# A change to a kernel

A Trainium2 kernel in raw Bass. Each change is traced through the code before it is run; then its result is given, and at the end why.

## The inputs

The reference program's inputs, by name, type and shape:

~~~text
L0_attn_x: float32 [2, 1024, 128]
L0_attn_Wq: float32 [128, 1024]
L0_attn_bq: float32 [1024]
L0_attn_Wkv: float32 [128, 256]
L0_attn_bkv: float32 [256]
L0_attn_Wo: float32 [1024, 128]
L0_ffn_router_w: float32 [128, 14]
L0_ffn_w1: float32 [14, 128, 256]
L0_ffn_b1: float32 [14, 256]
L0_ffn_w2: float32 [14, 256, 128]
L0_ffn_b2: float32 [14, 128]
L1_attn_W_in: float32 [128, 512]
L1_attn_W_delta: float32 [256, 256]
L1_attn_b_delta: float32 [256]
L1_attn_W_B: float32 [256, 16]
L1_attn_W_C: float32 [256, 16]
L1_attn_A_log: float32 [256, 16]
L1_attn_D_param: float32 [256]
L1_attn_W_out: float32 [256, 128]
L1_ffn_gate_w: float32 [8, 128]
L1_ffn_w1: float32 [8, 512, 128]
L1_ffn_w2: float32 [8, 128, 512]
~~~

## The kernel

This version passes the check below. Parts that the changes do not touch are left out, as marked.

~~~python
from contextlib import ExitStack
import numpy as np
import concourse.bass as bass
from concourse import mybir
ALU = mybir.AluOpType
ACT = mybir.ActivationFunctionType
F32 = mybir.dt.float32
BF16 = mybir.dt.bfloat16
F32R = mybir.dt.float32r
I32 = mybir.dt.int32
U32 = mybir.dt.uint32
AX_X = mybir.AxisListType.X
P = 128
B, T, D = 2, 1024, 128
NT = B * T // P
TB = T // P
BANK = 512
HEADS = 8
EPS = 1e-5
SCALE = float(D) ** -0.5
# ... lines 21 to 25 left out
MOE = [(14, 1, 2), (8, 2, 4), (8, 2, 4)]
ROWS = [(0, NT), (0, TB), (TB, NT)]
# ... lines 28 to 31 left out
LATE = 12
PAIRS_BESIDE = [2, 2, 1] * (LATE // 3)
assert AHEAD + sum(PAIRS_BESIDE) == 2 * PAIRS
W_ROW = [2 * f * P + (2 + D if m == 0 else 0) for m, (_, _, f) in enumerate(MOE)]
def small_constants():
    k, m = np.arange(P)[:, None], np.arange(P)[None, :]
    parts = {
# ... lines 39 to 43 left out
        "first": np.broadcast_to(np.arange(max(TILES))[None, :] * P, (P, max(TILES))),
# ... lines 45 to 52 left out
def positions():
    pos = np.arange(T, dtype=np.float32)[:, None]
    step = np.exp(np.float32(-np.log(10000.0)) * np.arange(0, D, 2, dtype=np.float32) / np.float32(D))
    angle = pos * step.astype(np.float32)[None, :]
    pe = np.zeros((T, D), np.float32)
# ... lines 58 to 60 left out
def build(nc, A, out, scratch):
    _, WHERE = small_constants()
    with ExitStack() as ctx:
        def sb(name, shape, dt=F32):
            return ctx.enter_context(nc.sbuf_tensor(name, shape, dt))
        def sem(name):
            return ctx.enter_context(nc.semaphore(name))
# ... lines 68 to 70 left out
        X = sb("X", [P, NT, D])
        XN = sb("XN", [P, NT, D])
        XNT = sb("XNT", [P, B * T])
        CST = sb("CST", [P, sum(b - a for a, b in list(WHERE.values())[-1:]) + list(WHERE.values())[-1][0]])
# ... lines 75 to 82 left out
        stats = sb("stats", [P, NT, 6])
        mv = sb("mv", [P, NT, 2])
        lnt = sb("lnt", [P, 6, NT])
        EM = 14
        span = [t1 - t0 for t0, t1 in ROWS]
        lg = sb("lg", [P, NT * EM])
        oh = sb("oh", [P, 3, NT * EM])
        ohb = sb("ohb", [P, NT * EM], BF16)
        rt = sb("rt", [P, 5, NT * EM])
        seg = [sb(f"seg{m}", [P, span[m] * MOE[m][0]]) for m in range(2)]
        seg.append(seg[1])
        rs1 = sb("rs1", [P, 12, NT])
# ... lines 95 to 97 left out
        wsel = [sb(f"wsel{m}", [P, MOE[m][1], span[m]]) for m in range(3)]
        slot = [sb(f"slot{m}", [P, MOE[m][1], span[m]], U32) for m in range(3)]
        eid = [sb("eid0", [P, TILES[0]], I32), sb("eid1", [P, 2 * TILES[1]], I32)]
        GA = sb("GA", [P, NT, D])
        w_in = sb("w_in", [P, 4 * D])
        w_dl = sb("w_dl", [P, 2, 2 * D])
# ... lines 104 to 108 left out
        w_out = sb("w_out", [P, 2, D])
# ... lines 110 to 112 left out
        rsum = sb("rsum", [P, TB])
        rinv = sb("rinv", [P, TB])
        KB = 256
        HEAD_END, MOE_END, END = 53 * KB, 90 * KB, 133 * KB
# ... lines 117 to 124 left out
        def room(at, shape, dt=F32):
            n = int(np.prod(shape))
            a = ROOM[:, at:at + n]
            if dt != F32:
                a = a.bitcast(dt)
            if len(shape) == 2:
                a = a.rearrange("p (a b) -> p a b", a=shape[0])
            return a
        peT = room(0, [T])
        wkv = room(4 * KB, [2 * D])
        wq = room(5 * KB, [2, D])
        wo = room(6 * KB, [HEADS, D])
        V = room(10 * KB, [TB, D])
        QF = room(14 * KB, [BANK])
        PR = room(16 * KB, [2, T])
        OT = room(24 * KB, [2, BANK])
# ... lines 141 to 149 stand in the diff
        MX = room(moe_at, [8, D])
        MXT = room(moe_at + 4 * KB, [8, P])
        MH = room(moe_at + 8 * KB, [8, P])
        MY = room(moe_at + 12 * KB, [8, D])
        W4 = (mw0[:, 0:4, :], mw0[:, 4:8, :], more_w, more_w2)
        X4 = (MX[:, 0:4, :], MX[:, 4:8, :], more_x, more_x2)
        BS = room(HEAD_END, [2, T])
        CS = room(HEAD_END + 8 * KB, [2, T])
        DL0 = room(HEAD_END + 16 * KB, [2, T])
        DU0 = room(HEAD_END + 24 * KB, [2, T])
        YA0 = room(HEAD_END + 32 * KB, [2, T])
        SR0 = room(HEAD_END + 40 * KB, [2, T])
        DA = room(HEAD_END + 48 * KB, [2, T])
        HS0 = room(HEAD_END + 56 * KB, [T])
        DB = room(HEAD_END + 60 * KB, [T])
        HC = room(HEAD_END + 64 * KB, [2, T])
        pickb = room(HEAD_END + 72 * KB, [16 * P]).bitcast(BF16).rearrange("p (r m) -> p r m", m=P)
        second_w = room(0, [8, 4 * P])
        UT1 = room(16 * KB, [2, T])
        SR1 = room(24 * KB, [2, T])
        DL1 = room(32 * KB, [2, T])
        DU1 = room(40 * KB, [2, T])
        mw1 = LATER[:, 2 * T:4 * T].rearrange("p (i n) -> p i n", i=4)
        MH1 = K1.rearrange("p (i n) -> p i n", n=P)
        MX1 = Q1[:, 0:BANK].rearrange("p (i n) -> p i n", n=D)
        c_half = Q1[:, BANK:T]
        MXT1 = room(51 * KB, [4, P])
        MY1 = room(49 * KB, [4, D])
        HS = DU0
        YA1 = DL0
        OW = GA[:, 0:8, :]
        chunks = lambda ap: ap.rearrange("p (c t) -> p c t", c=2)
        UTb, SRb, DLb, DUb, YAb = (BS, UT1), (SR0, SR1), (DL0, DL1), (DU0, DU1), (YA0, YA1)
        S1b = (DA, chunks(GA[:].rearrange("p t d -> p (t d)")))
        S2b = (room(HEAD_END + 56 * KB, [2, T]), chunks(XNT[:]))
        S3b = (HC, HC)
        R3 = zero[:].bitcast(BF16)
        G1b = (XNT[:].rearrange("p (t d) -> p t d", d=D), GA[:])
# ... lines 188 to 227 left out
        s_ex = sem("probs_ready")
        s_tc = sem("probs_transposed")
        s_ed = sem("probsT_ready")
        s_pv = sem("head_out_in_psum")
# ... lines 232 to 246 left out
        s_mr = sem("first_tile_result_in_psum")
        s_myp = [sem(f"expert_out_in_psum{m}") for m in range(2)]
        s_my = [sem(f"expert_out_ready{m}") for m in range(2)]
        s_mo = [[sem(f"expert_out_stored{m}{i}") for i in range(2)] for m in range(2)]
        s_g0 = [sem(f"first_rows_gathered{b}") for b in range(B)]
        s_g1 = [sem(f"second_rows_gathered{q}") for q in range(4)]
        s_gu = sem("gathered_added")
        s_gw = sem("gathered_weighted")
        s_up = sem("inner_in_psum")
        s_ue2 = sem("inner_ready")
        s_dp = sem("delta_in_psum")
        s_da1 = sem("delta_abs_ready")
        s_dr = sem("delta_psum_read")
# ... lines 260 to 291 left out
        ys = scratch["rows_out"]
        bcd = scratch["bc_rows"]
        moe_rows = [TILES[0], 2 * TILES[1]]
        zero_fills = sum(-(-n * D // BANK) for n in moe_rows)
# ... lines 296 to 308 left out
        FIRST = HEADS + 2
# ... lines 310 to 312 left out
        first_pair = [AHEAD + sum(PAIRS_BESIDE[:n]) for n in range(LATE)]
        block = ctx.enter_context(nc.Block())
        @block.sync
        def _(sp):
            def load_x(q):
                sp.dma_start(X[:, 4 * q:4 * q + 4, :],
# ... lines 319 to 327 left out
            for dst, src in ((wkv, A["Wkv"]),
                             (bk[:], A["bkv"][0:D].rearrange("(p o) -> p o", o=1)),
                             (bv, A["bkv"][D:2 * D].rearrange("(o d) -> o d", o=1).broadcast_to([P, D])),
# ... lines 331 to 342 left out
            for m in range(2):
                flat = xs[m].rearrange("(p r) d -> p (r d)", p=P)
                for c in range(0, moe_rows[m] * D, 512):
                    w = min(512, moe_rows[m] * D - c)
# ... lines 347 to 395 left out
                    spread_b_row(2 * h + 1)
                    spread_c_row(2 * h + 1)
            def first_expert_loads():
                e_n = MOE[0][0]
# ... lines 400 to 407 stand in the diff
                                 ).then_inc(s_mx[0][s], 16)
                    if not first:
                        sp.wait_ge(s_my[0], p - 3)
                    for i in range(4):
# ... lines 412 to 419 left out
            def rows(p, s):
                if not (isinstance(p, int) and p < 2):
# ... lines 422 to 424 left out
            def first_matrices(p, s):
                for i in range(2):
                    if not (isinstance(p, int) and p < 2):
# ... lines 428 to 434 left out
            def second_expert_loads():
                sp.wait_ge(s_sc[1], 16 * TB * MOE[1][1])
                sp.wait_ge(s_ex, 16 * TB)
                rows(0, 0)
                rows(1, 1)
                sp.wait_ge(s_pv, 4 * HEADS)
# ... lines 441 to 451 left out
                sp.wait_ge(s_sc[2], 16 * TB * MOE[2][1])
# ... lines 453 to 461 left out
            for q in range(4):
                sp.wait_ge(*((s_gu, NT + 2 * (q + 1)) if q < 2 else (s_oe, q + 1)))
                sp.dma_start(ov[:, 4 * q:4 * q + 4, :], X[:, 4 * q:4 * q + 4, :]).then_inc(s_end, 16)
            sp.wait_ge(s_end, 64)
        @block.gpsimd
        def _(pool):
# ... lines 468 to 475 left out
            def gather(m, k, t, dst, s):
                u = t - ROWS[m][0]
                nc.gpsimd.indirect_dma_start(
                    out=dst, out_offset=None, in_=ys[0][:, :] if m == 0 else ys[1][0:m * TILES[1] * P, :],
                    in_offset=bass.IndirectOffsetOnAxis(ap=slot[m][:, k, u:u + 1], axis=0)).then_inc(s, 16)
# ... lines 481 to 484 left out
            def attention_first():
                query_low(0, 0)
                for h in range(HEADS):
# ... lines 488 to 491 left out
                    if h:
                        scatter(0, range(NT * (h - 1) // (HEADS - 1), NT * h // (HEADS - 1)))
                    if h < HEADS - 1:
                        query_low(h + 1, 0)
            def y_add(n, c):
# ... lines 497 to 501 left out
                nc.gpsimd.dma_start(YA0[:, c, :], HC[:, c, :], accum_op=ALU.add).then_inc(s_xy[c], 16)
            def x_add(g, s):
                pool.wait_ge(s_we, 2 * g + 1 + s)
                if g >= FIRST:
                    pool.wait_ge(s_xo[s], 16 * (g - FIRST + 1))
                else:
                    pool.wait_ge(s_gu, NT)
                nc.gpsimd.dma_start(X[:, TB + 4 * s:TB + 4 * s + 4, :], OW[:, 4 * s:4 * s + 4, :], accum_op=ALU.add
# ... lines 510 to 515 stand in the diff
                    n = 2 * h
                    y_add(n, 0)
                    y_add(n, 1)
                    x_add(FIRST + h - 1, 0)
                    if h == 0:
                        pool.wait_ge(s_slot, 2)
                    scatter(1, range(TB * h // heads, TB * (h + 1) // heads))
                    y_add(n + 1, 0)
                    y_add(n + 1, 1)
                    x_add(FIRST + h - 1, 1)
                for n in range(2 * heads, STATE):
                    y_add(n, 0)
                    y_add(n, 1)
            attention_first()
# ... lines 530 to 535 stand in the diff
            scatter(2, range(TB, NT))
            def quarter(n):
                pool.wait_ge(s_sn, 2 * n + 2)
                pool.wait_ge(s_ya, 2 * n)
# ... lines 540 to 545 stand in the diff
                if not first:
                    pool.wait_ge(s_ya, 2 * n + c - 1)
                nc.gpsimd.tensor_tensor(YA1[:, c, :], YA1[:, c, :], HC[:, c, :], ALU.add).then_inc(s_ya, 1)
            pool.wait_ge(s_yi, 4)
            for n in range(SHARED):
                add(n, 0, False, n == 0)
                add(n, 1, False, n == 0)
            rows = [(q, k, t) for q in range(4) for k in range(2) for t in range(4)]
            def gathers(number):
                for q, k, t in [rows.pop(0) for _ in range(number)]:
                    if k == 0 and t == 0 and q % 2 == 0:
                        for i in range(2):
# ... lines 558 to 568 stand in the diff
            def deviation(ph):
                act.wait_ge(s_var, ph + 1)
                r = slice((ph % 2) * TB, (ph % 2 + 1) * TB)
                nc.scalar.activation(lnt[:, 1, r], lnt[:, 0, r], ACT.Sqrt).then_inc(s_sd, 1)
            def take_transposed(ph):
                for q in range(2):
                    act.wait_ge(s_tp, 2 * ph + q + 1)
                    nc.scalar.copy(XNT[:, (2 * (ph % 2) + q) * BANK:(2 * (ph % 2) + q + 1) * BANK],
                                   bank(TURN_BANK[ph] + q)).then_inc(s_xnt, 1)
            def gate_exp(ph):
                act.wait_ge(s_ein, ph + 1)
                n = NT * MOE[0][0] if ph == 0 else TB
# ... lines 581 to 584 left out
            take_transposed(0)
# ... lines 586 to 589 left out
            def out_evac(s, done):
                act.wait_ge(s_pv, done)
# ... lines 592 to 600 left out
            def weigh_out(g, s):
                act.wait_ge(s_wo, 2 * g + 1 + s)
                act.wait_ge(s_ri, 2 * g + 1 + s)
                if g >= FIRST:
                    act.wait_ge(s_xo[s], 16 * (g - FIRST + 1))
# ... lines 606 to 615 left out
            def exps(g, i):
# ... lines 617 to 620 left out
                nc.scalar.activation(PR[:, s, 0:nk], sc[:, 0:nk], ACT.Exp, bias=nmax[:, i % 4:i % 4 + 1],
                                     accum_out=rsum[:, i:i + 1]).then_inc(s_ex, 1)
            def head(g, pending, follow, last=False, split=True, after={}):
                for i in range(8):
                    if isinstance(g, int) and g in (0, FIRST - 1) and i == 3:
                        gate_exp(g // HEADS)
                    if i == 5 and last:
                        act.wait_ge(s_wsc, 16 * 8)
                        nc.scalar.activation(a_sc[:], a_lg[:], ACT.Exp).then_inc(s_as, 1)
                    if i == 2 and split:
                        query_high(g, 1)
                    if i == 6 and follow and split:
                        query_high(g + 1, 0)
                    if i == 1 and pending:
                        out_evac(0, 2 * g - 1)
                    if i == 6 and pending:
                        out_evac(1, 2 * g)
                    if pending and not split and i in (3, 7):
                        weigh_out(g - 1, i // 4)
                    if i < 2 and pending:
                        keep_turned(g - 1, 6 + i)
                    if i >= 2:
                        keep_turned(g, i - 2)
                    exps(g, i)
                    if i == 1 and not split:
                        query_out(g, 1)
                    if i == 5 and follow and not split:
                        query_out(g + 1, 0)
                    for step in after.get(i, ()):
                        step()
# ... lines 651 to 653 left out
                else:
                    act.wait_ge(s_du, 1)
                nc.scalar.activation(DA[:, c, :], DL0[:, c, :], ACT.Exp, scale=a_sc[:, c, n:n + 1]).then_inc(s_xdA, 1)
            def attention_first():
# ... lines 658 to 664 stand in the diff
                keep_turned(7, 6)
                out_evac(0, 15)
                keep_turned(7, 7)
                out_evac(1, 16)
            def front():
                take_transposed(2)
# ... lines 671 to 673 left out
            def attention_second():
                query_out(HEADS, 0)
                head(HEADS, False, True, split=False)
# ... lines 677 to 682 left out
                head(FIRST - 1, False, True, split=False, after={
                    1: (lambda: skip(0),), 3: (lambda: logarithm(0),), 7: (lambda: first_decay(0, 0),)})
                for g in range(FIRST, 16):
                    n = 2 * (g - FIRST)
                    head(g, True, g < 15, split=False, after={
# ... lines 688 to 728 left out
            def tile_hidden(p, i):
                act.wait_ge(s_mhp[1], 2 * p + i + 1)
                if i == 0 and not (isinstance(p, int) and p == 0):
# ... lines 732 to 734 left out
            def expert_step(p, s, times, more=True, before=None, beside=None):
# ... lines 736 to 741 left out
                if beside:
                    beside()
                tile_hidden(p, 1)
            def inner(b, steps=range(8)):
                for k, q in zip(sorted(steps), steps):
# ... lines 747 to 773 left out
            def decay(n, c):
                if isinstance(n, int) and n == 0:
# ... lines 776 to 786 left out
            act.wait_ge(s_sc[0], 16 * NT)
# ... lines 788 to 805 left out
            take_transposed(3)
# ... lines 807 to 819 left out
            for n in range(LATE):
                if n:
                    decay(n, 0)
                for k in range(PAIRS_BESIDE[n]):
                    p = first_pair[n] + k
                    expert_step(p, p % 2, 16 * ((p - 1) // 2), p + 1 < 2 * PAIRS,
# ... lines 826 to 834 stand in the diff
                r.then_inc(s_gw, 1)
            with act.Fori(LATE, STATE - 1) as n:
                decay(n, 0)
                decay(n, 1)
            weigh_rows(0)
            weigh_rows(1)
# ... lines 841 to 847 stand in the diff
            def keep_busy(at, number):
                for _ in range(number):
                    mm(bank(at), R3[:, 0:P], R3[:, 0:BANK], start=True, stop=True)
            def transposes(ph):
                for q in range(2):
                    pe.wait_ge(s_xn, 2 * ph + q + 1)
                    for t in range(4):
                        r = nc.tensor.transpose(PS[:, TURN_BANK[ph] + q, t * P:(t + 1) * P],
                                                XN[:, TB * (ph % 2) + 4 * q + t, :], ident)
                    r.then_inc(s_tp, 1)
            def logits(ph):
# ... lines 859 to 864 left out
                for t in range(TB * (ph % 2), TB * (ph % 2) + TB):
# ... lines 866 to 869 left out
            def ranks(m):
                n = span[m] * MOE[m][0]
                at, one, other = RANK_AT[m]
                pe.wait_ge(s_ohb, m + 1)
                if m == 2:
                    pe.wait_ge(s_lgr, 3)
# ... lines 876 to 882 stand in the diff
                for q in (2 * b, 2 * b + 1):
                    mm(bank(KEY_BANK[q]), wkv[:, 0:D], XNT[:, q * BANK:(q + 1) * BANK], start=True, stop=True).then_inc(s_kp, 1)
            def values(b):
                for q in (2 * b, 2 * b + 1):
                    for t in range(4):
                        dst = PS[:, VALUE_BANK[q], t * D:(t + 1) * D]
                        r = mm(dst, XNT[:, (4 * q + t) * P:(4 * q + t + 1) * P], wkv[:, D:2 * D], start=True, stop=True)
                    r.then_inc(s_vp, 1)
# ... lines 891 to 894 left out
            def query(g, h, b, hf):
                r = mm(bank(7), wq[:, h % 2 if isinstance(h, int) else parity[0], :],
                       XNT[:, b * T + hf * BANK:b * T + (hf + 1) * BANK], start=True, stop=b == 0)
                if b:
                    if isinstance(g, int) and g == HEADS:
# ... lines 900 to 906 left out
            values(0)
            logits(0)
            pe.wait_ge(s_ke, 2)
            def three(dst, a, b_, ra, rb, first):
                mm(dst, a[0][ra], b_[0][rb], start=first, stop=False, skip_group_check=True)
                mm(dst, a[0][ra], b_[1][rb], start=False, stop=False, skip_group_check=True)
                return mm(dst, a[1][ra], b_[0][rb], start=False, stop=True, skip_group_check=True)
            def scores(g, b, i, free):
                if free:
                    pe.wait_ge(s_ex, 8 * g + i - 1)
# ... lines 917 to 919 left out
                for lo in range(0, nk, BANK):
                    hi = min(nk, lo + BANK)
                    dst = PS[:, s + lo // BANK, 0:hi - lo]
                    if b:
                        mm(dst, Q1[:, i * P:(i + 1) * P], K1[:, lo:hi], start=True, stop=False, skip_group_check=True)
                    else:
                        three(dst, (QH, QL), (KH, KL), q, (slice(None), slice(lo, hi)), True)
                mm(PS[:, s + i // 4, (i % 4) * P:(i % 4 + 1) * P], identb[:], causalb[:], start=False, stop=True,
                   skip_group_check=True).then_inc(s_qk, 1)
            def turn(g, i, first=False):
                pe.wait_ge(s_ex, 8 * g + i + 1)
                for part in range(1 if i < 4 else 2):
                    c = i if i < 4 else 4 + 2 * (i - 4) + part
                    if not (first and c < 2):
# ... lines 934 to 939 left out
            def out_part(g, b, group, part, free=True):
                if part == 0:
                    pe.wait_ge(s_ed, 12 * g + (11 if group else 4))
                    if group or not (isinstance(g, int) and g == 0):
# ... lines 944 to 948 left out
                for j in ((2 * part, 2 * part + 1) if group else (part,)):
                    lo = max(0, j - 4 * group) * P
                    r = mm(PS[:, 6, lo:BANK], V[:, j, :], PT[:, 4 * group + j, lo:BANK], start=j == 0, stop=True,
                           skip_group_check=True)
                if part == 3:
                    r.then_inc(s_pv, 1)
            def inner(b, steps=range(8)):
                for q in steps:
# ... lines 957 to 971 left out
            def head(g, b, h, s, pending, follow):
                s_query = s_qr if b else s_qe
                pe.wait_ge(s_query, 2 * g + 1)
                for i in range(8):
                    opening = isinstance(g, int) and g in (0, FIRST - 1)
                    if opening and i == (1 if b else 4):
                        pe.wait_ge(s_lgr, b + 1)
                    if opening and i == 3:
                        if not b:
                            pe.wait_ge(s_ve, 2)
                        ranks(b)
                    if i == 4:
                        pe.wait_ge(s_query, 2 * g + 2)
                    scores(g, b, i, not (isinstance(g, int) and g == 0 and i < 2))
                    if i == 1:
                        if not isinstance(g, int) or g > 1:
# ... lines 988 to 995 stand in the diff
                        pe.wait_ge(s_wq[1 - s], follow)
                        parity[0] = 1 - s
                        query(g + 1, h + 1, b, 0)
                    if i < 2 and pending:
                        turn(g - 1, 6 + i)
                    if i >= 2:
                        turn(g, i - 2, isinstance(g, int) and g == 0)
                    if i == 0 and pending:
                        out_part(g - 1, b, 0, 2)
                        out_part(g - 1, b, 0, 3)
                    if pending and 2 <= i <= 5:
                        out_part(g - 1, b, 1, i - 2)
                    if i == 2 and pending:
                        pe.wait_ge(s_qr, 2 * g + 2)
                        project(g - 1, h - 1, 0)
                    if i == 6 and pending:
                        pe.wait_ge(*((s_qr, 2 * g + 3) if follow is not None else (s_we, 2 * g - 1)))
                        project(g - 1, h - 1, 1)
                    if i >= 6:
                        out_part(g, b, 0, i - 6, not opening)
# ... lines 1016 to 1032 left out
            def attention(b, front=None):
# ... lines 1034 to 1036 left out
                head(8 * b, b, 0, 0, False, 64 * b + 16)
# ... lines 1038 to 1047 left out
                head(8 * b + 1, b, 1, 1, b == 0, 64 * b + 32)
                with pe.Fori(1, 3) as r:
                    head(8 * b + 2 * r, b, 2 * r, 0, True, 64 * b + 16 * r + 16)
                    head(8 * b + 1 + 2 * r, b, 1 + 2 * r, 1, True, 64 * b + 16 * r + 32)
                head(8 * b + 6, b, 6, 0, True, 64 * b + 64)
                g = 8 * b + 7
                head(g, b, 7, 1, True, None)
# ... lines 1055 to 1057 left out
                def values_and_rows():
                    values(1)
# ... lines 1060 to 1067 left out
            def turn_rows(p, s, times, first=False):
                pe.wait_ge(s_mx[0][s], 16 * times)
                if not first:
# ... lines 1071 to 1083 left out
            def experts_first():
                def result(p, s, first=False):
                    if not first:
# ... lines 1087 to 1106 left out
            def turn_pair(p, s, times):
                pe.wait_ge(s_mx[1][s], 16 * times)
                if not (isinstance(p, int) and p == 0):
# ... lines 1110 to 1115 left out
            def hidden_tile(p, s, i, times):
                first = isinstance(p, int) and p == 0
                if i == 0:
                    pe.wait_ge(s_mt[1], p + 1)
                    pe.wait_ge(s_mw1[s], 32 * times)
                    if not first:
# ... lines 1122 to 1126 left out
            def result_tile(p, i):
                e = expert_of(p, i)
                if i == 0:
                    if isinstance(p, int) and p == 0:
# ... lines 1131 to 1186 left out
            def spread_c(n, free=True, shared=True):
                if free:
                    pe.wait_ge(s_hc, 2 * n)
                    if shared:
                        pe.wait_ge(s_hp, n - SHARED)
                spread_row(2, n + STATE).then_inc(s_c, 1)
            def through_identity(src, c, first):
                for hf in range(2):
                    r = mm(bank(4 + 2 * c + hf), ident, src[:, c, hf * BANK:(hf + 1) * BANK], start=first, stop=True,
                           skip_group_check=True)
                return r
            def add_y(n, c, first=False):
                pe.wait_ge(s_hc, 2 * n + c + 1)
                through_identity(HC, c, first).then_inc(s_yp, 1)
            def scan_out(b):
                if b == 0:
                    pe.wait_ge(s_yt, 2)
                    pe.wait_ge(s_dr, 8)
                    pe.wait_ge(s_rkr, 3)
                for q in range(2):
                    if b:
                        pe.wait_ge(s_yt, 4 + 2 * q)
                    for t in range(4):
                        tt = 4 * q + t
                        for k in range(2):
                            r = mm(PS[:, OUT_BANK[b] + q, t * P:(t + 1) * P], SRb[b][:, k, tt * P:(tt + 1) * P], w_out[:, k, :],
                                   start=(k == 0 and not b), stop=(k == 1), skip_group_check=b > 0)
                    r.then_inc(s_op, 1)
# ... lines 1215 to 1236 left out
            scan_out(0)
# ... lines 1238 to 1243 left out
            for n in range(LATE):
# ... lines 1245 to 1252 left out
            spread_c(LATE)
            pe.wait_ge(s_my[1], 2 * PAIRS)
            def late(n, part_of_base=None):
                spread_b(n + 1)
                add_y(n, 0, n is LATE)
                spread_c(n + 1, True, False)
                add_y(n, 1, n is LATE)
                if part_of_base is not None:
                    pe.wait_ge(s_ya, 2 * LATE - 1 + part_of_base)
                    through_identity(YA1, part_of_base, False)
            late(LATE, 0)
# ... lines 1264 to 1281 stand in the diff
        def _(dve):
            count = [0]
            def link(ins):
                count[0] += 1
# ... lines 1286 to 1288 left out
            stt, cp = nc.vector.scalar_tensor_tensor, nc.vector.tensor_copy
            def batch_tiles(ph):
                return range(TB * (ph % 2), TB * (ph % 2 + 1))
            def statistics(ph):
                for t in batch_tiles(ph):
                    if ph < 2 and t % 4 == 0:
                        dve.wait_ge(s_x[t // 4], 16)
                    r = nc.vector.bn_stats(stats[:, t, :], X[:, t, :])
                link(r)
            def variance(ph):
# ... lines 1299 to 1302 left out
                ts(lnt[:, 0, r[0]:r[-1] + 1], mv[:, r[0]:r[-1] + 1, 1], EPS, None, ALU.add).then_inc(s_var, 1)
            def rows_out(ph):
                tiles = batch_tiles(ph)
                ve, sd, r0, a, r1 = (lnt[:, i, tiles[0]:tiles[-1] + 1] for i in range(5))
                dve.wait_ge(s_var, ph + 1)
                dve.wait_ge(s_sd, ph + 1)
                link(nc.vector.reciprocal(r0, sd))
                link(tt(a, r0, r0, ALU.mult))
                link(tt(a, a, ve, ALU.mult))
                link(ts(a, a, -0.5, 1.5, ALU.mult, ALU.add))
                link(tt(r1, r0, a, ALU.mult))
                if ph >= 2:
                    dve.wait_ge(s_sc[0], 16 * NT)
                for t in tiles:
                    r = ts(XN[:, t, :], X[:, t, :], mv[:, t, 0:1], lnt[:, 4, t:t + 1], ALU.subtract, ALU.mult)
                    if t % 4 == 3:
                        r.then_inc(s_xn, 1)
            def route(m):
# ... lines 1321 to 1330 left out
                for k in range(k_n):
                    src = L
                    if k:
                        link(stt(v3(rt[:, 0, 0:n]), v3(oh[:, 0, 0:n]), -KEPT, L, ALU.mult, ALU.add))
# ... lines 1335 to 1337 left out
                    link(tt(v3(rt[:, 2, 0:n]), v3(rt[:, 1, 0:n]), iota, ALU.mult))
# ... lines 1339 to 1343 left out
                else:
                    tt(ohb[:, 0:n], oh[:, 0, 0:n], oh[:, 1, 0:n], ALU.add).then_inc(s_ohb, 1)
# ... lines 1346 to 1350 left out
            def first_slots(m):
# ... lines 1352 to 1356 left out
                link(nc.vector.tensor_tensor_scan(rt[:, 3, 0:n], seg[m][:, 0:n], rt[:, 2, 0:n], 0.0, ALU.mult, ALU.add))
                total = et(rt[:, 3, 0:n])[:, :, span[m] - 1]
                link(ts(rei[:, 0, 0:e_n], total, float(P - 1), None, ALU.add))
                link(ts(rei[:, 1, 0:e_n], rei[:, 0, 0:e_n], 7, 7, ALU.logical_shift_right, ALU.logical_shift_left))
                link(cp(re1[:, 0, 0:e_n], rei[:, 1, 0:e_n]))
                link(nc.vector.tensor_tensor_scan(re1[:, 1, 0:e_n], re1[:, 3, 0:e_n], re1[:, 0, 0:e_n], 0.0, ALU.mult, ALU.add))
                link(tt(re1[:, 2, 0:e_n], re1[:, 1, 0:e_n], re1[:, 0, 0:e_n], ALU.subtract))
            def row_slots(m):
# ... lines 1365 to 1368 left out
                link(tt(v3(rt[:, 4, 0:n]), v3(tl[:, 0:n]), rt[:, 3, 0:n].rearrange("p (e t) -> p t e", t=span[m]), ALU.add))
                link(tt(v3(rt[:, 4, 0:n]), v3(rt[:, 4, 0:n]), bc(re1[:, 2, 0:e_n], 1, span[m]), ALU.add))
                for k in range(k_n):
                    link(tt(rt[:, 2, 0:n], rt[:, 4, 0:n], oh[:, k, 0:n], ALU.mult))
                    place_ = rs1[:, 7 + k, 0:span[m]]
                    link(nc.vector.tensor_reduce(place_, v3(rt[:, 2, 0:n]), AX_X, ALU.add))
                    r = ts(slot[m][:, k, :], place_, float(TILES[1] * P if m == 2 else 0), None, ALU.add)
                r.then_inc(s_slot, 1)
            def tile_experts(m):
# ... lines 1378 to 1380 left out
                link(tt(cmp, bc(re1[:, 1, 0:e_n], 1, tn), bc(cst["first"][:, 0:tn], 2, e_n), ALU.is_le))
                link(nc.vector.tensor_reduce(lg[:, 0:tn], cmp, AX_X, ALU.add))
                ts(eid[m > 0][:, tn * max(0, m - 1):tn * max(0, m - 1) + tn], lg[:, 0:tn], float(e_n - 1), None, ALU.min).then_inc(s_eid, 1)
            def pick_weights(m):
# ... lines 1385 to 1389 left out
                if k_n == 1:
                    link(nc.vector.tensor_reduce(rs[:, 4, :], v3(rt[:, 1, 0:n]), AX_X, ALU.add))
                    link(nc.vector.reciprocal(wsel[m][:, 0, :], rs[:, 4, :]))
                else:
                    link(ts(rs[:, 4, :], rs[:, 6, :], 1.0, None, ALU.add))
                    link(nc.vector.reciprocal(wsel[m][:, 0, :], rs[:, 4, :]))
                    link(tt(wsel[m][:, 1, :], wsel[m][:, 0, :], rs[:, 6, :], ALU.mult))
# ... lines 1397 to 1415 left out
            rows_out(0)
            statistics(1)
            variance(1)
            def keys(b):
                dve.wait_ge(s_wat, 16 * 6)
                for q in (2 * b, 2 * b + 1):
# ... lines 1422 to 1424 left out
                    stt(kf, bank(KEY_BANK[q]), bk[:, 0:1], peT[:, sl], ALU.add, ALU.add).then_inc(s_kf, 1)
                    if b:
                        dve.wait_ge(s_kf, q + 3)
                        ts(K1[:, sl], kf, SCALE, None, ALU.mult).then_inc(s_ke, 1)
                        continue
                    dve.wait_ge(s_kf, 2 * q + 1)
                    ts(kf, kf, SCALE, None, ALU.mult).then_inc(s_kf, 1)
# ... lines 1432 to 1436 left out
            def values(b):
                if b:
                    dve.wait_ge(s_pv, 2 * HEADS)
                for q in (2 * b, 2 * b + 1):
                    dve.wait_ge(s_vp, q + 1)
                    tt(V[:, 4 * (q % 2):4 * (q % 2) + 4, :], bank(VALUE_BANK[q]).rearrange("p (t d) -> p t d", d=D),
                       bc(bv, 1, 4), ALU.add).then_inc(s_ve, 1)
# ... lines 1444 to 1447 left out
            def q_evac(g, hf, first=False):
                dve.wait_ge(s_qp, 2 * g + hf + 1)
                if not first:
                    dve.wait_ge(s_qe, 2 * g + hf)
                stt(QF, bank(7), bq[:, bass.ds(g, 1)], peT[:, hf * BANK:(hf + 1) * BANK], ALU.add,
                    ALU.add).then_inc(s_qr, 1)
# ... lines 1454 to 1460 left out
            def inverse(g, s, earlier=True):
                dve.wait_ge(s_ex, 8 * g + 4 + 4 * s)
# ... lines 1463 to 1465 left out
            def add_out(g, s, x_prev):
# ... lines 1467 to 1470 left out
                if batch[0] and g >= FIRST:
                    dve.wait_ge(s_xo[s], 16 * (16 - FIRST))
                for t in range(4):
                    q = 4 * s + t
                    x = X[:, 8 * batch[0] + q, :]
                    r = stt(x, PS[:, 7, t * P:(t + 1) * P], rinv[:, q:q + 1], x, ALU.mult, ALU.add)
                r.then_inc(s_we, 1)
            def head(g, pending, follow, x_prev=True, beside=None, after={}):
                for i in range(8):
                    neg_max(g, i)
                    if beside and i in beside:
                        beside[i]()
                    if i == 0 and pending:
                        inverse(g - 1, 1, not isinstance(g, int) or g > 1)
                    if i == 1 and not batch[0]:
                        q_evac(g, 1)
                    if i == 3 and pending and not batch[0]:
                        add_out(g - 1, 0, x_prev)
                    if i == 4:
                        inverse(g, 0, not isinstance(g, int) or g > 0)
                    if i == 5 and follow and not batch[0]:
                        q_evac(g + 1, 0)
                    if i == 7 and pending and not batch[0]:
                        add_out(g - 1, 1, x_prev)
                    for step in after.get(i, ()):
                        step()
# ... lines 1497 to 1499 left out
            def expert_rows(p, s):
                dve.wait_ge(s_mtp[0], p + 1)
                cp(MXT[:, 4 * s:4 * s + 4, :], bank(s).rearrange("p (i n) -> p i n", n=P)).then_inc(s_mt[0], 1)
            def attention_first():
# ... lines 1504 to 1512 stand in the diff
                def pickers(r):
                    return lambda: cp(pickb[:, 8 * r:8 * r + 8, :], bc(cst["pick"][:, 8 * r:8 * r + 8], 2, P)).then_inc(s_pk, 1)
                head(7, True, False, after={1: (pickers(0),), 2: (pickers(1),), 4: (pickers(2),), 5: (pickers(3),)})
                inverse(7, 1)
                keys(1)
                values(1)
# ... lines 1519 to 1522 left out
            def first_drive(n, c):
# ... lines 1524 to 1528 left out
                tt(drive, DU0[:, c, :], BS[:, n % 2, :], ALU.mult).then_inc(s_xdb, 1)
            def first_scan(n, c):
# ... lines 1531 to 1535 left out
                nc.vector.tensor_tensor_scan(HS0, DA[:, c, :], drive, 0.0, ALU.mult, ALU.add).then_inc(s_xsn, 1)
            def first_c(n, c):
# ... lines 1538 to 1541 left out
                tt(HC[:, c, :], HS0, CS[:, n % 2, :], ALU.mult).then_inc(s_xhc, 1)
# ... lines 1543 to 1550 left out
            def attention_second():
                batch[0] = 1
                head(HEADS, False, True, after={
                    6: (lambda: combine_first(0),), 7: (lambda: statistics(2), lambda: variance(2))})
                rows_out(2)
# ... lines 1556 to 1559 left out
                link(ts(a_sc[:], a_sc[:], -1.0, None, ALU.mult))
                bc_copy()
                sizes = step_parts(0)
                head(FIRST - 1, False, True, beside=routing(1), after={
                    **{i: (part,) for i, part in zip((1, 2, 4, 5), sizes)},
                    7: (lambda: first_drive(0, 0), lambda: combine_first(1))})
                for g in range(FIRST, 16):
                    n = 2 * (g - FIRST)
                    head(g, True, g < 15, True, after={
# ... lines 1569 to 1586 left out
            def experts_first():
                def result(p, w, s, times):
# ... lines 1589 to 1591 left out
                    tt(MY[:, 4 * s:4 * s + 4, :], bank(4).rearrange("p (i n) -> p i n", n=P),
                       W4[w][:, :, 4 * P + 2:4 * P + 2 + D], ALU.add).then_inc(s_my[0], 1)
# ... lines 1594 to 1609 left out
            def combine_first(b):
                dve.wait_ge(s_g0[b], 16 * TB)
                for t in batch_tiles(b):
                    r = stt(X[:, t, :], GA[:, t, :], wsel[0][:, 0, t:t + 1], X[:, t, :], ALU.mult, ALU.add)
                    r.then_inc(s_gu, 1)
                dve.wait_ge(s_gu, TB * (b + 1))
            def combine_second():
                for q in range(2):
                    dve.wait_ge(s_gw, q + 1)
                    x = X[:, 4 * q:4 * q + 4, :]
                    for k in range(2):
                        if k:
                            dve.wait_ge(s_gu, NT + 2 * q + 1)
                        at = 8 * q + 4 * k
                        tt(x, G1b[0][:, at:at + 4, :], x, ALU.add).then_inc(s_gu, 1)
            def step_parts(b):
                w, e, ln, dl = S1b[b], S2b[b], S3b[b], DLb[b]
                def one_plus():
                    dve.wait_ge(s_da1, 5 * b + 5)
                    ts(w, e, 1.0, None, ALU.add).then_inc(s_dw, 1)
                def lost():
                    dve.wait_ge(s_dw, b + 1)
                    link(stt(e, w, 1.0, e, ALU.subtract, ALU.subtract))
# ... lines 1633 to 1635 left out
                def more():
                    dve.wait_ge(s_dl, b + 1)
                    link(tt(dl, dl, ln, ALU.add))
                def times():
# ... lines 1640 to 1642 left out
                    tt(DUb[b], dl, UTb[b], ALU.mult).then_inc(s_du, 1)
# ... lines 1644 to 1664 left out
            def state(n, free, late=False, shared=2):
                u = 2 * n
                dve.wait_ge(s_b, n + 1)
                for c in (1, 0):
# ... lines 1669 to 1672 left out
                    tt(drive, DU1[:, c, :], spread, ALU.mult).then_inc(s_db, 1)
                for c in range(2):
                    dve.wait_ge(s_dA, u + c + 1)
                    dve.wait_ge(s_db, u + 2 - c)
                    if free:
                        dve.wait_ge(s_hc, u + c - 1)
                        if c == 1 and (shared > 1 or n is LATE):
                            dve.wait_ge(s_hp, n - SHARED)
                    drive = DB if c else PS[:, 0:2, :].rearrange("p a n -> p (a n)")
                    nc.vector.tensor_tensor_scan(HS[:, c, :], DA[:, c, :], drive, 0.0, ALU.mult,
                                                 ALU.add).then_inc(s_sn, 1)
                dve.wait_ge(s_c, n + 1)
                if shared:
                    dve.wait_ge(s_cc, n + 1 - SHARED)
                for c in range(2):
                    dve.wait_ge(s_sn, u + c + 1)
                    if late:
                        dve.wait_ge(s_yp, 2 * n - 2 * LATE - 1 + c)
                    elif free:
                        dve.wait_ge(s_ya, u + c - 1)
                    w = BANK if c == 1 and shared else T
                    spread = PS[:, 2:4, :].rearrange("p a n -> p (a n)")
                    tt(HC[:, c, 0:w], HS[:, c, 0:w], spread[:, 0:w], ALU.mult).then_inc(s_hc, 1)
            def gated_first():
                dve.wait_ge(s_ue2, 8)
                for c in range(2):
                    dve.wait_ge(s_xy[c], 16 * STATE)
                    tt(SR0[:, c, :], YA0[:, c, :], SR0[:, c, :], ALU.mult).then_inc(s_yt, 1)
            def gated_second():
                for hf in range(2):
                    sl = slice(hf * BANK, (hf + 1) * BANK)
# ... lines 1704 to 1711 stand in the diff
            statistics(3)
            variance(3)
            n = STATE - 3
            first_scan(n, 0)
            first_drive(n, 1)
            first_c(n, 0)
            rows_out(3)
# ... lines 1719 to 1732 left out
            scan_out(0)
            more()
            times()
            for n in range(SHARED + 1):
                state(n, n > 0, shared=n - SHARED + 1 if n >= SHARED else 0)
            with dve.Fori(SHARED + 1, LATE) as n:
                state(n, True)
            state(LATE, True, shared=0)
            with dve.Fori(LATE + 1, STATE) as n:
                state(n, True, late=True, shared=0)
# ... lines 1743 to 1749 stand in the diff
    get = lambda n: np.asarray(inputs[n])
    by_partition = lambda a: a.reshape(-1, P).T
    cst, _ = small_constants()
    def rows_of(w):
# ... lines 1754 to 1756 left out
    w_0 = np.concatenate([rows_of(get("L0_ffn_w1")), rows_of(get("L0_ffn_w2")), b1.reshape(-1, 2, P).transpose(0, 2, 1),
                          np.broadcast_to(b2[:, None, :], (b2.shape[0], P, D))], 2)
    w_1 = np.concatenate([rows_of(get("L1_ffn_w1").transpose(0, 2, 1)), rows_of(get("L1_ffn_w2").transpose(0, 2, 1))], 2)
    data = {
        "x": get("L0_attn_x"), "Wkv": get("L0_attn_Wkv"), "bkv": get("L0_attn_bkv"), "bq": by_partition(get("L0_attn_bq")),
        "WqH": get("L0_attn_Wq").reshape(D, HEADS, D).transpose(1, 0, 2), "Wo": get("L0_attn_Wo"),
# ... lines 1763 to 1774 left out
    out = nc.dram_tensor("out_0", (B, T, D), F32, kind="ExternalOutput").ap()
    tiles = (TILES[0], 2 * TILES[1])
    scratch = {
        "rows_in": [nc.dram_tensor(f"rows_in{m}", (n * P, D), F32, kind="Internal").ap() for m, n in enumerate(tiles)],
        "rows_out": [nc.dram_tensor(f"rows_out{m}", (n * P, D), F32, kind="Internal").ap() for m, n in enumerate(tiles)],
        "bc_rows": nc.dram_tensor("bc_rows", (32, T), F32, kind="Internal").ap(),
# ... lines 1781 to 1784 left out
~~~

## The check

Each version is built for the chip and then run in the instruction-level simulator with its race detector on. The run must end, and the outputs must be finite and agree with the reference within bounds. A version can fail by a data race, a semaphore race, a deadlock, NaN or inf, wrong values, a read of memory that it has not written, or a refusal by the build. The simulator fills memory that was never written with NaN and refuses most reads of bytes that still belong to an earlier tile.

## Change 1, to the kernel above

~~~diff
--- before.py
+++ after.py
@@ -141,9 +141,9 @@
         bv = room(28 * KB, [D])
         KF = room(92 * KB, [2, BANK])
         PT = room(29 * KB, [12, BANK])
-        more_w = room(29 * KB, [4, W_ROW[0]])
-        more_w2 = room(29 * KB + 4 * W_ROW[0], [4, W_ROW[0]])
-        more_x = room(50 * KB, [4, D])
+        more_w = room(96 * KB, [4, W_ROW[0]])
+        more_w2 = room(96 * KB + 4 * W_ROW[0], [4, W_ROW[0]])
+        more_x = room(117 * KB, [4, D])
         more_x2 = room(MOE_END, [4, D])
         mw0 = room(HEAD_END, [8, W_ROW[0]])
         moe_at = MOE_END - 16 * KB
@@ -400,8 +400,6 @@
                 sp.wait_ge(s_eid, 1)
                 sp.wait_ge(s_sc[0], 16 * NT)
                 def group(p, s, first):
-                    if s == 2 and first:
-                        sp.wait_ge(s_pv, 2 * HEADS)
                     if not first:
                         sp.wait_ge(s_mtp[0], p - 3)
                     sp.dma_start(X4[s], xs[0][bass.ds(p * 4 * P, 4 * P), :].rearrange("(i p) d -> p i d", p=P)
@@ -510,6 +508,7 @@
                                     ).then_inc(s_xo[s], 16)
             def attention_second():
                 for t in range(TB, NT):
+                    pool.wait_ge(s_ex, 8 * (FIRST - 1) + t - TB + 1 if t < NT - 1 else 8 * (FIRST - 1) + TB - 2)
                     gather(0, 0, t, GA[:, t, :], s_g0[1])
                 heads = 2 * HEADS - FIRST
                 for h in range(heads):
@@ -530,6 +529,8 @@
             for i in range(2):
                 pool.wait_ge(s_mo[0][i], 16 * (QUADS // 2))
             for t in range(TB):
+                if t in (3, 5, 7):
+                    pool.wait_ge(s_ex, 8 * HEADS + t // 2)
                 gather(0, 0, t, GA[:, t, :], s_g0[0])
             attention_second()
             pool.wait_ge(s_slot, 3)
@@ -540,6 +541,8 @@
                 pool.wait_ge(s_cc, n + 1 - SHARED)
                 nc.gpsimd.tensor_tensor(HC[:, 1, BANK:T], HS[:, 1, BANK:T], c_half, ALU.mult).then_inc(s_hp, 1)
             def add(n, c, shared=True, first=False):
+                if c == 0 and shared:
+                    quarter(n)
                 if c == 1 and shared:
                     pool.wait_ge(s_hp, n + 1 - SHARED)
                 pool.wait_ge(s_hc, 2 * n + c + 1)
@@ -558,11 +561,10 @@
                             pool.wait_ge(s_mo[1][i], 16 * (PAIRS // 2) * (q // 2 + 1))
                     gather(1 + q // 2, k, 4 * q + t, G1b[q // 2][:, 8 * (q % 2) + 4 * k + t, :], s_g1[q])
             for n in range(SHARED, LATE):
-                quarter(n)
-                if n > LATE // 2 - 2:
-                    gathers(2)
                 add(n, 0)
                 add(n, 1)
+                if n > LATE // 2 - 2:
+                    gathers(1)
             gathers(len(rows))
         @block.scalar
         def _(act):
@@ -658,7 +660,7 @@
                 query_high(0, 0)
                 act.wait_ge(s_zero, 1)
                 nc.scalar.activation(lnt[:, 5, 0:1], zero[:, 0:1], ACT.Exp)
-                head(0, False, True, after={1: (lambda: take_transposed(1),)})
+                head(0, False, True, after={0: (lambda: take_transposed(1),)})
                 with act.Fori(1, 7) as g:
                     head(g, True, True)
                 head(7, True, False, True)
@@ -826,9 +828,9 @@
                                 (lambda: decay(n, 1)) if n and k == 0 else None,
                                 (lambda: copy_c(n, n > SHARED)) if n >= SHARED and k == 0 else None)
             pair_out(2 * PAIRS - 1, 1, 16 * (PAIRS - 1))
-            def weigh_rows(q):
-                act.wait_ge(s_g1[q], 16 * 8)
-                for k in range(2):
+            def weigh_rows(q, ks=(0, 1)):
+                act.wait_ge(s_g1[q], 16 * 4 * len(ks))
+                for k in ks:
                     for t in range(4):
                         row = G1b[q // 2][:, 8 * (q % 2) + 4 * k + t, :]
                         r = nc.scalar.activation(row, row, ACT.Copy, scale=wsel[1 + q // 2][:, k, 4 * (q % 2) + t:4 * (q % 2) + t + 1])
@@ -841,7 +843,7 @@
             decay(STATE - 1, 0)
             decay(STATE - 1, 1)
             weigh_rows(2)
-            weigh_rows(3)
+            weigh_rows(3, (0,))
         @block.tensor
         def _(pe):
             mm = nc.tensor.matmul
@@ -876,7 +878,7 @@
                 mm(PS[:, at, one:one + n], beforeb[:], ohb[:, 0:n], start=True, stop=True)
                 mm(PS[:, at, other:other + n], onesb[:], ohb[:, 0:n], start=True, stop=True).then_inc(s_rk, 1)
             pe.wait_ge(s_zero, 1)
-            keep_busy(0, 34)
+            keep_busy(0, 35)
             pe.wait_ge(s_cst, 16)
             def keys(b):
                 pe.wait_ge(s_xnt, 2 * b + 2)
@@ -988,8 +990,9 @@
                             pe.wait_ge(s_we, 2 * g - 2)
                         parity[0] = s
                         query(g, h, b, 1)
+                    if isinstance(g, int) and g == 0 and i == 0:
+                        transposes(1)
                     if isinstance(g, int) and g == 0 and i == 1:
-                        transposes(1)
                         logits(1)
                     if i == 5 and follow is not None:
                         pe.wait_ge(*((s_we, 2 * g - 1) if pending else (s_qr, 2 * g + 2)))
@@ -1264,18 +1267,18 @@
             late(LATE + 1, 1)
             with pe.Fori(LATE + 2, STATE - 1) as n:
                 late(n)
-            def add_rows(q):
+            def add_rows(q, ks=(0, 1)):
                 pe.wait_ge(s_gw, q + 1)
-                for k in range(2):
+                for k in ks:
                     at = 8 * (q % 2) + 4 * k
                     mm(bank(OUT_BANK[1] + q % 2), ident, GA[:, at:at + 4, :].rearrange("p t d -> p (t d)"),
-                       start=(k == 0), stop=(k == 1), skip_group_check=True)
+                       start=(k == 0), stop=(k == ks[-1]), skip_group_check=True)
             pe.wait_ge(s_sn, 2 * STATE - 1)
             add_rows(2)
             keep_busy(OUT_BANK[1] + 1, 8)
             add_y(STATE - 1, 0)
             add_y(STATE - 1, 1)
-            add_rows(3)
+            add_rows(3, (0,))
             scan_out(1)
             pe.wait_ge(s_oe, 4)
         @block.vector
@@ -1504,9 +1507,10 @@
                 batch[0] = 0
                 q_evac(0, 0, True)
                 keys_low()
+                rows_out(1)
                 steps = routing(0)
                 route_tokens = steps.pop(0)
-                head(0, False, True, beside=steps, after={1: (lambda: rows_out(1), lambda: values(0), route_tokens)})
+                head(0, False, True, beside=steps, after={1: (lambda: values(0), route_tokens)})
                 head(1, True, True, False)
                 with dve.Fori(2, 7) as gg:
                     head(gg, True, True)
@@ -1704,8 +1708,8 @@
                     for c in range(2):
                         dve.wait_ge(s_yp, 2 * (STATE - LATE) - 1 + c)
                         tt(SR1[:, c, sl], bank(4 + 2 * c + hf), SR1[:, c, sl], ALU.mult).then_inc(s_yt, 1)
-            def scan_out(b):
-                for q in range(2):
+            def scan_out(b, halves=(0, 1)):
+                for q in halves:
                     dve.wait_ge(s_op, 2 * b + q + 1)
                     x = X[:, 8 * b + 4 * q:8 * b + 4 * q + 4, :].rearrange("p t d -> p (t d)")
                     tt(x, bank(OUT_BANK[b] + q), x, ALU.add).then_inc(s_oe, 1)
@@ -1743,7 +1747,13 @@
             dve.wait_ge(s_oe, 2)
             combine_second()
             gated_second()
-            scan_out(1)
+            scan_out(1, (0,))
+            dve.wait_ge(s_g1[3], 16 * 8)
+            for t in range(12, 16):
+                r = stt(X[:, t, :], GA[:, t, :], wsel[2][:, 1, t - 8:t - 7], X[:, t, :], ALU.mult, ALU.add)
+            r.then_inc(s_gu, 1)
+            dve.wait_ge(s_gu, NT + 5)
+            scan_out(1, (1,))
 def kernel(**inputs):
     import concourse.bacc as bacc
     from concourse.bass_utils import run_bass_kernel_spmd as run
~~~

### Trace

1. The diff, in order:
   - `more_w`, `more_w2` and `more_x` move inside ROOM from 29/50 KB to 96/117 KB.
   - `sp.wait_ge(s_pv, 2 * HEADS)` is dropped from `group`.
   - The batch-1 gathers get `s_ex` waits, and so do batch-0 gathers t = 3, 5, 7.
   - `quarter(n)` moves into `add`.
   - `gathers(2)` becomes `gathers(1)` after the adds.
   - `take_transposed(1)` and `transposes(1)` move from i = 1 to i = 0.
   - `weigh_rows` takes `ks`, and q = 3 weighs only k = 0.
   - `keep_busy` goes from 34 to 35.
   - `add_rows` takes `ks`, and q = 3 adds only k = 0.
   - `rows_out(1)` moves before head 0.
   - DVE `scan_out` takes `halves`.
   - DVE weighs GA tiles 12..15 into X itself.

2. Room. `W_ROW[0]` is 2*2*128 + 2 + 128 = 642, and 4*642 = 2568 floats. The two tiles cover floats 24576 to 29712, and `more_x` starts at 117*256 = 29952. It holds 512 floats and ends at 119 KB, inside END at 133 KB. KF (92 to 96 KB) ends where `more_w` starts, and `pickb` starts at 125 KB. The range overlaps SR0 (93-101), DA (101-109), HS0 (109-113), DB (113-117) and HC (117-125). Those belong to the scan of batch 0. Its input comes from `take_transposed(2)`, from `rows_out(2)`, after `combine_first(0)`. That waits for all of `s_g0[0]`, whose gathers follow `pool.wait_ge(s_mo[0][i], 16 * (QUADS // 2))`, so the first experts are over.

3. Does dropping `s_pv >= 16` expose anything? It protected PT and V at 29 KB and above, where `more_w` used to lie. The new range does not touch PT (29 to 53 KB). Whether QH, QL, KH or KL lie at 96 KB and above stands in lines left out, so this is not settled further.

4. Pool waits. For batch 0, t = 3, 5, 7 wait for `s_ex` 65, 66, 67, that is exps(8,0..2). DVE needs `s_g0[0]` only in `combine_first(0)` after i = 6 of head 8, so no cycle forms. For batch 1, t = 8..14 wait for 73..79 and t = 15 for 78. The highest needs exps(9,6), whose `neg_max(9,6)` precedes `combine_first(1)` at i = 7. `x_add` begins at g = 10, after these gathers. No cycle here either.

5. `quarter`. The first loop calls `add(n, c, False, ...)`, so `shared` is false and no quarter runs. From n = SHARED, `add(n, 0)` runs `quarter(n)` first, as before. Its waits `s_sn >= 2n+2` and `s_ya >= 2n` come before the same add as earlier, and `add(n, 1)` finds `s_hp` raised. Closed.

6. Head 0. DVE does `rows_out(1)` before head 0, so `s_xn` reaches 4 with no need of head 0's scores. PE issues scores(0), then transposes(1). ACT does exps(0,0), then `take_transposed(1)`. `logits(1)` stays at i = 1, after the transposes. No cycle is visible. The bank of TURN_BANK[1] is in a line left out.

7. Gather count. LATE is 12, so `n > 6 - 2`, that is n > 4, gives one gather each for at most n = 5..11, seven at most. `rows` holds 4*2*4 = 32 entries in order q, k, t. The last `gathers(len(rows))` issues at least 25 of them. Quarter q = 3 is entries 24..31: k = 0 is 24..27, k = 1 is 28..31. All eight fall in that last burst.

8. Which waits stand between entries 27 and 28? The only one in `gathers` is under `if k == 0 and t == 0 and q % 2 == 0`, met by q = 0 and q = 2. For q = 3 none is met. All eight gathers end in `.then_inc(s, 16)` on the same `s_g1[3]`, so the semaphore runs from 0 to 128 with eight DMAs in flight.

9. The reader. `weigh_rows(3, (0,))` runs `act.wait_ge(s_g1[q], 16 * 4 * len(ks))`, that is `s_g1[3] >= 64`. Before the change it was 128, the full total, which only completion of all eight can give. Is 64 tied to the k = 0 gathers? The Trainium skill, "DMA: Bandwidth & Descriptors", states that two DMAs in flight on one semaphore can fill each other's count, and that DMAs on the same queue are not ordered in completion. Increments from k = 1 gathers into GA tiles 12..15 can therefore make 64 while part of GA tiles 8..11 has not landed. ACT then reads and overwrites `row` for tiles 8..11.

10. Could another wait of ACT cover it? Before `weigh_rows(3, (0,))` come `decay` and `weigh_rows(2)`, the latter on `s_g1[2] >= 64*2`, the full total of q = 2. Neither waits for entries 24..27. DVE's `dve.wait_ge(s_g1[3], 16 * 8)` is full, but it is on another engine and later in the chain. The suspicion stands: a wait that different increments can meet.

11. The rest of the tail. `s_gu` is 16 after `combine_first`, 20 after `combine_second` and 21 after the new block; the wait for NT + 5 = 21 agrees. SP's waits for 18 and 20 are still met by the old increments. `wsel[2][:, 1, 4..7]` matches tiles 12..15, and `G1b[1]` at 8 + 4 + t is GA 12..15. PE's `add_rows(3, (0,))` has `start` and `stop` on one matmul, and `scan_out(1)` accumulates after it. Arithmetic is preserved: k = 1 is added once, by DVE.

12. Weighing. Values, counts and cycles hold on the printed lines. The certain fault is structural: `s_g1[3] >= 64` against eight concurrent gathers of 16 each. It exists on every schedule because no line orders the last four after the first four, and a race detector that follows semaphores should name it as a semaphore race. A data race on GA 8..11 is the same fault seen from memory. What remains against this is a checker that takes same-queue gathers as completing in order.

Verdict before the run: it fails with a semaphore race (chance of passing: 17 in 100).

### Result

The version failed with a semaphore race.

~~~text
SemaphoreRace: Activation (I-2978) waits for semaphore $190 second_rows_gathered3 >= 64, which can be met by Pool (I-1577) (incremented it to 16), Pool (I-1580) (incremented it to 32), Pool (I-1583) (incremented it to 48), Pool (I-1586) (incremented it to 64) and also by Pool (I-1589) (incremented it to 80), Pool (I-1592) (incremented it to 96), Pool (I-1595) (incremented it to 112), Pool (I-1598) (incremented it to 128): on hardware the wait may pass after either.
~~~

## Trying a fix

Steps 8 to 10 of the trace found this fault. The wait >= 64 of I-2978 is `weigh_rows(3, (0,))`; Pool's I-1577 to I-1586 are likely the k = 0 gathers and I-1589 to I-1598 the k = 1 gathers. A full count of 128 needs all eight.

~~~diff
--- before.py
+++ after.py
@@ -830,5 +830,5 @@
             pair_out(2 * PAIRS - 1, 1, 16 * (PAIRS - 1))
             def weigh_rows(q, ks=(0, 1)):
-                act.wait_ge(s_g1[q], 16 * 4 * len(ks))
+                act.wait_ge(s_g1[q], 16 * 8)
                 for k in ks:
                     for t in range(4):
~~~

The eight gathers of q = 3 raise `s_g1[3]` to exactly 128, so no increment is left that the wait could mistake, and DVE already waits for the same total. No printed gather waits for this weighing, so no cycle appears. The split between ACT and DVE stays, and no semaphore is added. The remaining risk is a second fault that the first hid, likely in the moved `more_w` range or its dropped wait, whose neighbours are partly left out. Chance of passing: 86 in 100.

The patched version passed the check.

The run confirms that the full total of `s_g1[3]` closes the race, and that no second fault was hidden from this check; the patched version was not run on a chip. The patch removes the fault with more order than needed: Activation now also waits for the four k = 1 gathers, whose rows only DVE reads, and gives up that overlap. The split of the weighing stays. A semaphore of its own for those four, awaited by DVE at 64, would keep the overlap.

## Why change 1 failed

The deciding rule is on the Trainium skill's DMA page: DMAs in flight that share a semaphore can fill each other's count, and one queue does not order their completion. Before the change the wait stood at the full total, which is why it was safe. By that page a chip would be harmed too: Activation could scale part of GA tiles 8..11 before the rows land, and a late row would stay unweighted or be missed by `add_rows`.

The trace in hindsight. Steps 8 and 9 decided it. Step 3 is false in "PT and V at 29 KB and above": V is `room(10 * KB, [TB, D])`, 10 to 14 KB; only PT starts at 29 KB. Step 4 is false in "`x_add` begins at g = 10": `x_add(FIRST + h - 1, 0)` with h = 0 gives g = 9, though it still follows the gathers. Step 10 says of `decay` that it does not wait for the gathers, while most of its body is left out; the message bears that out. Steps 3 and 6 also leave QH, QL, KH, KL and TURN_BANK open; the patched version leaves those lines alone, so the check accepts them. The message removes step 12's doubt about same-queue order.

To carry over. When a change splits a group of DMAs between two consumers and lowers one wait to a partial count, check each DMA on that semaphore that the wait does not count. Its increment is safe if it is ordered after the wait, or after the increments that the wait counts. If it is ordered after neither, wait for the full total, add that order, or give each subset its own semaphore.
